# A change to a kernel

A Trainium2 kernel in raw Bass. Each change is traced through the code before it is run; then its result is given, and at the end why.

## The inputs

From the reference program:

~~~python
kernel_name = 'mk_gnn_resnorm_d4_gnn_r8_47b7a5'
~~~

The reference program's inputs, by name, type and shape:

~~~text
x: float32 [12500, 64]
src: int32 [412500]
dst: int32 [412500]
edge_attr_32: float32 [412500, 32]
edge_type_64: int32 [412500]
edge_weight1: float32 [412500, 1]
L0_gnn_basis: float32 [64, 64, 64]
L0_gnn_comp: float32 [64, 64]
L0_gnn_bias: float32 [64]
L0_gnn_res_w: float32 [64, 64]
L0_gnn_res_b: float32 [64]
L0_gnn_gamma: float32 [64]
L0_gnn_beta: float32 [64]
L1_gnn_W1: float32 [64, 128]
L1_gnn_b1: float32 [128]
L1_gnn_W2: float32 [128, 64]
L1_gnn_b2: float32 [64]
L2_gnn_mW1: float32 [160, 128]
L2_gnn_mb1: float32 [128]
L2_gnn_mW2: float32 [128, 64]
L2_gnn_mb2: float32 [64]
L2_gnn_uW1: float32 [128, 128]
L2_gnn_ub1: float32 [128]
L2_gnn_uW2: float32 [128, 64]
L2_gnn_ub2: float32 [64]
~~~

## The kernel

This version passes the check below. Parts that the changes do not touch are left out, as marked.

~~~python
import numpy as np
import concourse.bass as bass
from concourse import mybir
from contextlib import ExitStack
F32 = mybir.dt.float32
I32 = mybir.dt.int32
BF16 = mybir.dt.bfloat16
ALU = mybir.AluOpType
ACT = mybir.ActivationFunctionType
AX = mybir.AxisListType
N = 12500
E = 412500
# ... lines 13 to 16 left out
K = 24
KB = 26
EB = K * P
NB = 135
NR = 64
NQ = K // 4
ACCW = NP + P
NPAD = NB * EB - E
KL = -(-E // P) - (NB - 1) * K
FAR = 1 << 20
NCH = NB * K
MW = 4 * K + 1
# ... lines 29 to 33 left out
MA = 5 * KA + 1
# ... lines 35 to 45 left out
def build(nc, x, xT, meta, metaA, dstp, d0, d0s, jrow, half, dstr, wgt, efT, base, basa, ident, iota, basis, compT, l0v, res_wT,
          W1, l1b1, W2, l1b2, mW1, mb1, mW2, mb2, uW1, ub1, uW2, ub2, out):
    ctx = ExitStack()
    with ctx:
# ... lines 50 to 84 left out
        mt = [sb(f"mt{j}", [P, MA], I32) for j in range(2)]
        ix = [sb(f"ix{j}", [P, KA], I32) for j in range(2)]
        rel = [sb(f"rel{j}", [P, K]) for j in range(2)]
        PT_ = ctx.enter_context(nc.psum_tensor("ps", [P, 4096], F32))
# ... lines 89 to 130 left out
        def at(b, n):
            return type(b) is int and b == n
        def reg(e, v):
            return v if type(v) is int else e.snap(v)
# ... lines 135 to 323 left out
        def typed_pass(sm, block, s):
# ... lines 325 to 348 left out
            wgt_ = [mt[j][:, MA - KA:MA].bitcast(F32) for j in range(2)]
            def two(v):
                return v.rearrange("p (s k) -> p s k", k=KA)
            def sync(e):
                def load(b, j):
                    e.dma_start(mt[j][:, :], metaA[b]).then_inc(sm[f"m{j}"], 16)
                def store(b, j, i):
                    if at(b, NA - 1):
                        e.wait_ge(sm[f"av{(TL - 1) % 3}"], copied(b, TL - 1))
                    else:
                        e.wait_ge(sm[f"av{(TR - 1) % 3}"], reg(e, copied(b, TR - 1)))
                    e.dma_start(Aj[j][i], aj[j]).then_inc(sm[f"o{j}"], 16)
                def turn(b, j, i):
                    if type(b) is not int or b + 2 < NA:
                        b = reg(e, b)
                        e.wait_ge(sm["pw"], reg(e, b + 1))
# ... lines 365 to 372 left out
            def gpsimd(e):
                def turn(b, j, i):
                    if not at(b, 0):
                        e.wait_ge(sm["pe"], reg(e, b))
                    e.wait_ge(sm["ix"], reg(e, b + 1))
# ... lines 378 to 383 left out
            def vector(e):
# ... lines 385 to 392 left out
                def prep(b, j, loaded, n):
                    e.wait_ge(sm[f"m{j}"], loaded)
                    nc.vector.scalar_tensor_tensor(out=ix[j][:, :], in0=mt[j][:, 0:KA], scalar=float(NR),
                                                   in1=mt[j][:, KA:2 * KA], op0=ALU.mult, op1=ALU.add).then_inc(sm["ix"], 1)
                    nc.vector.tensor_scalar(cl[j][:, 0:KA], mt[j][:, 0:KA], 7, None, ALU.logical_shift_right)
                    nc.vector.tensor_scalar(cl[j][:, KA:2 * KA], mt[j][:, 0:KA], P - 1, None, ALU.bitwise_and)
                    nc.vector.tensor_tensor(vw[j][:, 0:KA], mt[j][:, 2 * KA:3 * KA], mt[j][:, 3 * KA:4 * KA], ALU.subtract)
                    nc.vector.tensor_tensor(vw[j][:, KA:2 * KA], mt[j][:, 3 * KA + 1:4 * KA + 1], mt[j][:, 2 * KA:3 * KA],
                                            ALU.subtract)
                    nc.vector.tensor_tensor(rl[j][:, :], mt[j][:, 2 * KA:3 * KA], mt[j][:, 3 * KA:3 * KA + 1].to_broadcast([P, KA]),
# ... lines 403 to 421 left out
                def turn(b, j, i):
                    first, last, b = at(b, 0), at(b, NA - 1), reg(e, b)
                    n, c0, c1, c2 = reg(e, b + 1), reg(e, 3 * b), reg(e, 3 * b + 1), reg(e, 3 * b + 2)
# ... lines 425 to 431 left out
                    if not last:
                        prep(b + 1, 1 - j, 16 * (i + 1 + j), reg(e, b + 2))
# ... lines 434 to 454 left out
            def tensor(e):
                e.sem_inc(sm["pe"], 1)
                def turn(b, j, i):
                    first, last, b = at(b, 0), at(b, NA - 1), reg(e, b)
                    n, done = reg(e, b + 1), [reg(e, 3 * b + h) for h in range(4)]
# ... lines 460 to 480 left out
            def scalar(e):
                e.sem_inc(sm["o0"], 16)
                e.sem_inc(sm["o1"], 16)
                def turn(b, j, i):
                    done = [reg(e, 3 * b + h) for h in (1, 2, 3)]
# ... lines 486 to 494 left out
        def conv(table, tag, stores):
            def body(sm, block, s):
# ... lines 497 to 510 left out
                def load(e, h, b, j, i):
                    u = 2 * j + h
                    if type(b) is int:
# ... lines 514 to 530 left out
                def vector(e):
# ... lines 532 to 555 left out
                    def turn(b, j, i):
                        if type(b) is not int or b:
# ... lines 558 to 575 left out
                def tensor(e):
# ... lines 577 to 586 left out
                    def turn(b, j, i):
                        e.wait_ge(sm["ce"], 8 * b + 4)
                        for h in range(2):
                            e.wait_ge(sm[f"w{2 * j + h}"], 16 * i + 16)
                            for c in range(NT // 2):
                                t = NT // 2 * h + c
                                if type(b) is int and t % PT == 0:
# ... lines 594 to 597 left out
                            if h == 0 and (type(b) is not int or b):
# ... lines 599 to 617 left out
        def general(sm, table, typed, wide, stores=0):
# ... lines 619 to 627 left out
            def chunks(e, f):
                with e.Fori(0, NB, 1) as b:
                    with e.Fori(0, K, 1) as k:
                        f(b, k, b * K + k)
# ... lines 632 to 634 left out
            def sync(e):
# ... lines 636 to 642 left out
                def f(b, k, c):
                    e.wait_ge(sm["sk"], c + 1)
                    e.dma_start(mI, meta[b][:, 0:3 * K].rearrange("p (s k) -> p s k", k=K)[:, :, bass.ds(k, 1)],
# ... lines 646 to 649 left out
                e.wait_ge(sm["sk"], NB * K + 1)
# ... lines 651 to 695 left out
            def vector(e):
# ... lines 697 to 739 left out
                def g(t):
                    e.wait_ge(sm["st"], t + (NB * K + 1))
# ... lines 742 to 748 left out
        def ln_vector(e, link, sm, src, d, sq, pre=None):
# ... lines 750 to 1033 left out
                        e.wait_ge(sm["ep"], g - 1)
                        e.wait_ge(sm["eq"], g - 1)
                    for h in range(2):
                        for t in range(n):
                            last = nc.tensor.matmul(PS[2 + 2 * h + g % 2][:, t * P:(t + 1) * P],
                                                    xT2[g % 2][:, t * P:(t + 1) * P],
                                                    wA[:, h * P:(h + 1) * P], start=True, stop=True)
                        last.then_inc(sm["pp"], 1)
            @block.vector
            def _(e):
                link = chain(e, sm["d"])
                for v in (OH[1][:, 3000:3000 + P], wA[64:128, :], wB[64:128, :], wC[64:128, :]):
                    nc.vector.memset(v, 0.0).then_inc(sm["zq"], 1)
                for g, (t0, n) in enumerate(GRP):
                    e.wait_ge(sm["pe"], g + 1)
                    a = PS[g % 2][:, 0:n * P].rearrange("p (t f) -> p t f", f=P)[:, :, 0:64]
                    nc.vector.tensor_tensor(z3[:, t0:t0 + n, :], a, bc_f(dinv[:, t0:t0 + n], n, 64),
                                            ALU.mult).then_inc(sm["ev"], 1)
                e.wait_ge(sm["ev"], NG)
                e.wait_ge(sm["xb"], 1)
                def pre(p):
                    link(nc.vector.tensor_tensor(z3[:, PC[p], :], z3[:, PC[p], :], x3[:, PC[p], :], ALU.add))
                step = ln_vector(e, link, sm, z3, z3, sq3, pre)
                for p in range(NPC + 1):
                    step(p)
                e.wait_ge(sm["r"], 1)
                link(nc.vector.reciprocal(st2[:, :], st2[:, :]))
                for p in range(NPC):
                    nc.vector.tensor_tensor(x3[:, PC[p], :], z3[:, PC[p], :], bc_f(st2[:, PC[p]], PT),
                                            ALU.mult).then_inc(sm["tv"], 1)
                for g, (t0, n) in enumerate(GRP):
                    e.wait_ge(sm["pp"], 2 * g + 2)
                    if g >= 3:
                        e.wait_ge(sm[f"o{g % 3}"], 32 * (g // 3))
                    b = PS[4 + g % 2][:, 0:n * P].rearrange("p (t f) -> p t f", f=P)
                    nc.vector.tensor_tensor(pq[g % 3][:, 0:n, 128:256], b,
                                            bc_t(vec(V_MB1, 128), n, P), ALU.add).then_inc(sm["eq"], 1)
            @block.gpsimd
            def _(e):
                nc.gpsimd.tensor_tensor(x3, x3, bc_t(vec(V_B2), NT, 64), ALU.add).then_inc(sm["xb"], 1)
                e.wait_ge(sm["ev"], NG)
                nc.gpsimd.memset(acc[:, :], 0.0)
            @block.scalar
            def _(e):
                for p in range(NPC):
                    ln_scalar(e, sm, z3, sq3, p)
                roots(e, sm, 1, st2[:, :])
                def xcopy(g):
                    n = GRP[g][1]
                    e.wait_ge(sm["xt"], g + 1)
                    if g >= 2:
                        e.wait_ge(sm["pp"], 2 * g - 2)
                    nc.scalar.activation(xT2[g % 2][0:64, 0:n * P], PS[g % 2][0:64, 0:n * P], ACT.Copy).then_inc(sm["xc"], 1)
                xcopy(0)
                for g, (t0, n) in enumerate(GRP):
                    if g + 1 < NG:
                        xcopy(g + 1)
                    e.wait_ge(sm["pp"], 2 * g + 1)
                    if g >= 3:
                        e.wait_ge(sm[f"o{g % 3}"], 32 * (g // 3))
                    b = PS[2 + g % 2][:, 0:n * P].rearrange("p (t f) -> p t f", f=P)
                    nc.scalar.activation(pq[g % 3][:, 0:n, 0:128], b, ACT.Copy).then_inc(sm["ep"], 1)
        def wide(sm, block, s):
            HR, ST = 96, 3
            C = K // ST
            HK, NH, SW = K // 2, K * P // 2, C * P
            oh = [OH[j][:, 0:K * P // 2].bitcast(BF16).rearrange("p (k n) -> p k n", n=P) for j in range(2)]
            gv = [G[j][:, 0:K * P].rearrange("p (k n) -> p k n", n=P) for j in range(2)]
            parts = [v.bitcast(BF16) for v in (OH[0][:, K * P // 2:K * P // 2 + 3 * SW // 2],
                                               OH[1][:, K * P // 2:K * P // 2 + 3 * SW // 2], Z[:, K * P:K * P + 3 * SW // 2])]
            part = [v.rearrange("p (c s f) -> p s c f", c=C, s=3) for v in parts]
            te = [Z[:, 0:K * P], s.enter_context(nc.sbuf_tensor("te", [P, K * P], F32))[:, :]]
            dr = s.enter_context(nc.sbuf_tensor("dr", [HR, K * P], I32))
            total = s.enter_context(nc.sbuf_tensor("total", [P, P], F32))
            qw = [[s.enter_context(nc.sbuf_tensor(f"qw{j}{h}", [P, P], F32)) for h in range(2)] for j in range(2)]
            step = [PT_[:, SW * q:SW * (q + 1)] for q in range(ST)]
            step3 = [v.rearrange("p (c f) -> p c f", f=P) for v in step]
            ag = PS[6][:, 0:3 * P]
            ioP, col, turned = PS[7][:, 0:P], PS[7][0:HR, P:P + 2], PS[6][:, 3 * P:4 * P]
            def sync(e):
# ... lines 1114 to 1128 stand in the diff
                for j in range(2):
                    e.wait_ge(sm[f"m{j}"], 16 * (NB // 2 + 1 - j))
                    e.wait_ge(sm[f"f{j}"], 48 * (NB // 2 + 1 - j))
                e.wait_ge(sm["dq"], 16 * NB)
            def gpsimd(e):
                def turn(b, j, i):
                    if not at(b, 0):
                        e.wait_ge(sm["x2"], reg(e, b))
                    e.wait_ge(sm[f"m{j}"], 16 * i + 16)
                    e.sem_inc(sm["pool"], 1)
                    for k in range(KL if at(b, NB - 1) else K):
                        e.indirect_dma_start(gv[j][:, k, :], None, Pd,
                                             bass.IndirectOffsetOnAxis(ap=mt[j][:, k:k + 1], axis=0)
                                             ).then_inc(sm[f"g{j}"], 16)
                short_blocks(e, turn, NB)
            def vector(e):
                e.sem_inc(sm["x2"], 1)
                nc.vector.tensor_copy(ioP, io[:, :]).then_inc(sm["io"], 1)
                def prep(j, loaded, n, row):
                    e.wait_ge(sm[f"m{j}"], loaded)
                    nc.vector.tensor_scalar(col, mt[j][0:HR, 3 * K:4 * K].rearrange("p (h k) -> p h k", h=2)[:, :, 0],
                                            pcol[0:HR, :], None, ALU.add)
                    nc.vector.tensor_tensor(rel[j][:, 0:K], mt[j][:, 2 * K:3 * K],
                                            mt[j][:, 3 * K:3 * K + 1].to_broadcast([P, K]), ALU.subtract).then_inc(sm["rel"], 1)
                    e.wait_ge(sm["rel"], n)
                    e.wait_ge(sm["dq"], row)
                    nc.vector.tensor_tensor(te[j][0:HR, :].rearrange("p (h n) -> p h n", h=2),
                                            dr[:, :].rearrange("p (h n) -> p h n", h=2),
                                            col.unsqueeze(2).to_broadcast([HR, 2, NH]), ALU.is_equal).then_inc(sm["ot"], 1)
                def targets(j):
                    nc.vector.tensor_tensor(oh[j], bc_t(ioP, K, P), bc_f(rel[j][:, 0:K], K, P),
                                            ALU.is_equal).then_inc(sm["oh"], 1)
                def gather(q, j, n):
                    e.wait_ge(sm[f"p{q}"], n)
                    nc.vector.tensor_tensor(step[q], step[q], G[j][:, SW * q:SW * (q + 1)], ALU.add).then_inc(sm[f"x{q}"], 1)
                def middle(q, n):
                    e.wait_ge(sm[f"hi{q}"], n)
                    nc.vector.scalar_tensor_tensor(out=step3[q], in0=step3[q], scalar=0.0, in1=part[q][:, 0], op0=ALU.max,
                                                   op1=ALU.subtract).then_inc(sm[f"y{q}"], 1)
                def low(q, n):
                    e.wait_ge(sm[f"c{q}"], n)
                    nc.vector.tensor_tensor(part[q][:, 2], step3[q], part[q][:, 1], ALU.subtract).then_inc(sm[f"o{q}"], 1)
                def add_parts(b):
                    e.wait_ge(sm["ag"], b)
                    nc.vector.tensor_reduce(total[:, :], ag.rearrange("p (s f) -> p f s", s=3), AX.X,
                                            ALU.add).then_inc(sm["sm"], 1)
                def add(b, n):
                    at = e.value_load(basei[0:1, bass.ds(b, 1)], min_val=0, max_val=N)
                    e.wait_ge(sm["tr"], n)
                    dst = acc[:, bass.ds(at, P)]
                    nc.vector.tensor_tensor(dst, dst, turned, ALU.add).then_inc(sm["acc"], 1)
                def turn(b, j, i):
                    first, last, b = at(b, 0), at(b, NB - 1), reg(e, b)
                    n = reg(e, b + 1)
                    if not last:
                        prep(1 - j, 16 * (i + 1 + j), reg(e, b + 2), 16 * b + 32)
                    e.wait_ge(sm[f"g{j}"], 16 * K * i + 16 * (KL if last else K))
                    gather(0, j, n)
                    if last:
                        middle(0, n)
                        add_parts(b)
                        add(b - 1, b)
                        low(0, n)
                        return
                    gather(1, j, n)
                    middle(0, n)
                    gather(2, j, n)
                    if not first:
                        add_parts(b)
                    middle(1, n)
                    if not first:
                        add(b - 1, b)
                    low(0, n)
                    middle(2, n)
                    low(1, n)
                    low(2, n)
                    targets(1 - j)
                e.wait_ge(sm["io"], 1)
                prep(0, 16, 1, 16)
                targets(0)
                short_blocks(e, turn, NB)
                add_parts(NB)
                add(NB - 1, NB)
            def scalar(e):
                def load(b, j):
                    for h in range(2):
                        at = e.value_load(halfi[0:1, bass.ds(2 * b + h, 1)], min_val=0, max_val=N)
                        e.dma_start(qw[j][h][0:HR, :], Qd[bass.ds(at, HR), :]).then_inc(sm[f"f{j}"], 16)
                def high(q, n):
                    e.wait_ge(sm[f"x{q}"], n)
                    nc.scalar.activation(part[q][:, 0], step3[q], ACT.Relu).then_inc(sm[f"hi{q}"], 1)
                def middle(q, n):
                    e.wait_ge(sm[f"y{q}"], n)
                    nc.scalar.activation(part[q][:, 1], step3[q], ACT.Copy).then_inc(sm[f"c{q}"], 1)
                def turn(b, j, i):
                    n = reg(e, b + 1)
                    high(0, n)
                    if at(b, NB - 1):
                        middle(0, n)
                        return
                    high(1, n)
                    middle(0, n)
                    high(2, reg(e, b + 2))
                    middle(1, n)
                    middle(2, n)
                    if type(b) is not int or b + 2 < NB:
# ... lines 1235 to 1238 left out
            def tensor(e):
# ... lines 1240 to 1245 left out
                def agg(j, q, chunks=K):
# ... lines 1247 to 1256 left out
                def turn(b, j, i):
                    first, last, b = at(b, 0), at(b, NB - 1), reg(e, b)
                    nxt = 1 if at(b, NB - 2) else 0 if last else ST
                    n = reg(e, b + 1)
                    if not first:
                        turned_sum(b)
                    for q in range(1 if last else ST):
                        e.wait_ge(sm[f"o{q}"], n)
                        agg(j, q, KL if last else K)
# ... lines 1266 to 1271 left out
                e.wait_ge(sm["ot"], 1)
# ... lines 1273 to 1426 left out
        edge_phase(["m0", "m1", "f0", "f1", "dq", "w", "io", "ot", "oh", "rel", "pool", "ag", "tr", "sm", "acc"] + [
# ... lines 1428 to 1430 left out
def _blocks(a, fill, NB=NB, K=K):
    full = np.empty(((NB + 2) * K * P,), a.dtype)
    full[:E], full[E:] = a.reshape(-1), fill
    return full.reshape(NB + 2, K, P).transpose(0, 2, 1)
def kernel(**inputs):
# ... lines 1436 to 1451 left out
    d0 = np.full((max((NB + 2) * K, (NA + 2) * KA) + 1,), N, np.int32)
    d0[:-(-E // P)] = g["dst"][::P]
    d0a = np.stack([d0[KA * b:KA * b + KA + 1] for b in range(NA + 2)])
    d0b = np.stack([d0[K * b:K * b + K + 1] for b in range(NB + 2)])
    arrays = {
        "x": xp.reshape(NT, P, 64).transpose(1, 0, 2).reshape(P, NT * 64),
        "xT": xp.T,
        "meta": np.concatenate([src, typ, dst, np.broadcast_to(d0b[:, None, :], (NB + 2, P, K + 1))], axis=2),
# ... lines 1460 to 1462 left out
        "half": d0[None, :(NB + 2) * K:K // 2],
# ... lines 1464 to 1468 left out
        "efT": ef.reshape(NB + 2, K, P, 32).transpose(0, 3, 1, 2),
# ... lines 1470 to 1501 left out
~~~

## The check

Each version is built for the chip and then run in the instruction-level simulator with its race detector on. The run must end, and the outputs must be finite and agree with the reference within bounds. A version can fail by a data race, a semaphore race, a deadlock, NaN or inf, wrong values, a read of memory that it has not written, or a refusal by the build. The simulator fills memory that was never written with NaN and refuses most reads of bytes that still belong to an earlier tile.

## Change 1, to the kernel above

~~~diff
--- before.py
+++ after.py
@@ -1114,15 +1114,21 @@
                 for j in range(2):
                     for h in range(2):
                         e.dma_start(qw[j][h][HR:P, :], mW1[128:160, :]).then_inc(sm["w"], 16)
+                def indices(b, j):
+                    e.dma_start(mt[j][:, 0:MW], meta[b]).then_inc(sm[f"m{j}"], 16)
                 def load(b, j):
-                    e.dma_start(mt[j][:, 0:MW], meta[b]).then_inc(sm[f"m{j}"], 16)
                     e.dma_start(dr[:, :], dstr[b].to_broadcast([HR, K * P])).then_inc(sm["dq"], 16)
                     e.dma_start(te[j][HR:P, :], efT[b].rearrange("f c n -> f (c n)")).then_inc(sm[f"f{j}"], 16)
                 def turn(b, j, i):
                     if type(b) is not int or b + 2 < NB:
+                        e.wait_ge(sm[f"g{j}"], 16 * K * i + 16 * K)
+                        e.wait_ge(sm["rel"], reg(e, b + 1))
+                        indices(b + 2, j)
                         e.wait_ge(sm["x2"], reg(e, b + 2))
                         load(b + 2, j)
+                indices(0, 0)
                 load(0, 0)
+                indices(1, 1)
                 e.wait_ge(sm["ot"], 1)
                 load(1, 1)
                 short_blocks(e, turn, NB)
~~~

### Trace

1. The diff has four parts.
   - `indices(b, j)` is new. It holds the DMA of `meta[b]` into `mt[j][:, 0:MW]`, adding 16 to `m{j}`.
   - `load` loses that DMA and keeps `dr` (on `dq`) and `te[j][HR:P]` (on `f{j}`).
   - `turn` gains waits on `g{j}` and `rel`, then `indices(b + 2, j)`, ahead of the old `x2` wait.
   - The start issues `indices(0, 0)`, `load(0, 0)`, `indices(1, 1)`, waits for `ot`, and issues `load(1, 1)`.

2. Numbers. NB = 135 and K = 24. `prep(1 - j, 16 * (i + 1 + j), ...)` fits b = 2i + j. KL = 3223 - 3216 = 7. The turn acts for b up to 132, so the short block 134 is never waited on by the new `g{j}` line. At b = 0 the wait is g0 >= 384; at b = 61 (j = 1, i = 30), g1 >= 11904; at b = 132 (i = 66), g0 >= 25728. Vector's wait for a full block uses the same expression.

3. Can the early write of `mt[j]` overtake a gather's index read? Block b issues 24 indirect DMAs, each adding 16 to `g{j}`. No later gather on this semaphore exists yet, because block b + 2 first needs `m{j}` at 16i + 32, which only `indices(b + 2, j)` supplies. The count 384(i + 1) is therefore the full total. By the Trainium skill's DMA page, a full increment means all the data has landed, so every index has been consumed. The wait closes this.

4. Can it overtake Vector? `prep` for block b reads `mt[j]` twice: `tensor_scalar(col, mt[j][0:HR, 3 * K:4 * K]...)`, then the subtraction that increments `rel`. `prep(0)` gives 1, and turn b - 1 gives b + 1. Sync waits for b + 1, so the subtraction for b has completed. Does that cover the `col` read, which has no increment? It stands directly before the subtraction on the same engine. The Trainium skill calls VectorE's queue strict FIFO; an unheld instruction may start early, but the later one consumes its input behind the earlier. Besides, `.then_inc(sm["rel"], 1)` followed by `e.wait_ge(sm["rel"], n)` is what makes `col` readable for the comparison. The read is over before `rel` rises. The comparison itself reads `dr` and `col`, not `mt`; `targets` reads `rel[j]`, not `mt`.

5. Are there other readers of `mt[j]`? The printed Scalar helpers use `halfi`, `qw`, `step3` and `part`. Some Tensor and Scalar lines are left out; nothing printed shows them touching an int32 index tile, and no verdict is drawn from them.

6. Did the old `m{j}` wait carry an `x2` guarantee that is now lost? Pool waits itself: `e.wait_ge(sm["x2"], reg(e, b))`. For block b + 2 that is x2 >= b + 2; with the initial increment this means `gather(2, ...)` of block b is done, so `G[j]` is free, and `pool` is incremented only afterwards. Vector's `prep` for b + 2 runs in its turn b + 1, after its own `gather(2, j, n)` of b. That gather waited for `p2`, the last step of block b, before `te[j]` is rewritten. `dr` still loads after x2 >= b + 2, beyond the comparison of b + 1, which stands at the start of Vector's turn b. No protection was lost.

7. Can a wait on `m{j}` be met by the wrong increments? Waits for 16i + 16 stand on Pool before the gathers and on Vector before the `rel` increment. Both precede the next DMA through the new waits, so only one DMA per `m{j}` is in flight. The final targets are 16 * 68 for j = 0 and 16 * 67 for j = 1; the issued blocks are 68 and 67.

8. Is there a cycle? Turn 0: g0 reaches 384 once Pool sees m0 = 16, with x2 = 1 satisfying its turn 1 too; `rel` = 1 comes from `prep(0)`, which needs m0 and dq = 16, both issued at the start. Middle turn b = 61: gathers of 61 need x2 >= 61, which Vector reaches by finishing `gather(2)` of 59, and the index row of 61, issued by Sync in turn 59. `rel` = 62 comes from Vector's turn 60, needing dq = 16 * 62, issued by Sync in turn 59. Neither depends on Sync's turn 61. Both new waits were already implied by the old x2 >= b + 2, since `gather(2)` of b follows Vector's `g{j}` wait and `prep(b)`. No cycle is added. At b = 133 and 134 the turn does nothing.

9. Startup: `indices(1, 1)` moves before the `ot` wait and writes only `mt[1]`, which nothing printed in this phase reads before m1. `load(1, 1)` still waits before overwriting `dr`. The DMA's shape, queue and tile are those of the removed line, and no space is added.

10. Weighing: no fault was found. The riskiest access is the early overwrite of `mt[j]` while block b is being computed; `e.wait_ge(sm[f"g{j}"], 16 * K * i + 16 * K)` with the `rel` wait closes it. The residual risk is in the unprinted lines. The forecast is a pass.

Verdict before the run: it passes the check (chance of passing: 91 in 100).

### Result

The version failed with a data race.

~~~text
RaceCondition: Single-core race (core 0)
WRITE(ps) without proper synchronization with prior op READ(ps) which is DVE instruction #6026, but this WRITE is only synchronized with DVE instructions through #6025.
Prior Instruction I-13543 : DVE TensorTensor wait:S[dq]>=16 out=[dt.float32@Z_set:[[6370, 96], [1, 3072]]] in=[dt.int32@dr_set:[[3072, 96], [1, 3072]], dt.float32@ps_set+3712:[[4096, 96], [1, 2], [0, 1536]]] op=AluOpType.is_equal  update:S[ot]++1
Current Instruction I-13546 : DVE TensorScalarPtr wait:S[m1]>=16 out=[dt.float32@ps_set+3712:[[4096, 96], [1, 2]]] in=[dt.int32@mt1_set+72:[[126, 96], [12, 2]], dt.float32@pcol_set:[[1, 96], [1, 1]]] op0=AluOpType.add reverse0=False op1=AluOpType.bypass reverse1=False apply_transpose=False is_tensor_scalar_addr=False is_scalar_tensor_tensor=False is_tensor_tensor_scan=False negate_second_output=False 
~~~

## Trying a fix

DVE I-13546 writes `col` (`ps_set+3712`, `PS[7][0:HR, P:P+2]`) in turn 0's `prep(1, ...)`. DVE I-13543, the `is_equal` of `prep(0, 16, 1, 16)`, reads that `col` and increments `ot`. The write waits only for m1 >= 16. Before the change Sync waited for ot >= 1 before the `meta` DMA of block 1, so m1 carried the comparison's completion. `indices(1, 1)` now precedes that wait. The `rel` wait precedes the comparison and cannot cover it. Vector needs its own `ot` wait before `short_blocks`; this keeps the early index load. From turn 1 on, the previous turn's `middle(0, n)` waits `hi0`, which Scalar raises after `x0`, itself behind the preceding `prep`. Only startup lacks this cover, so the turns' `prep` needs no further wait.

~~~diff
--- before.py
+++ after.py
@@ -1213,4 +1213,5 @@
                 prep(0, 16, 1, 16)
                 targets(0)
+                e.wait_ge(sm["ot"], 1)
                 short_blocks(e, turn, NB)
                 add_parts(NB)
~~~

The new wait orders I-13543's read of `col` before turn 0 rewrites it. The awaited increment comes from an instruction already issued that needs only dq >= 16, so no cycle arises. The second `ot` increment belongs to `prep(1)`, behind this wait, so its count is not raced. No space is added. The remaining risk is a left-out reader that relied on m1 or `pool` implying `ot` at startup. Chance of passing: 88 in 100.

The patched version passed the check.

The run confirms that Vector's `ot` wait closes the race on `col`; the patched version was not run on a chip. The patch cures the fault and keeps `indices(1, 1)` early. The wait could also stand before the write of `col` in `prep`, for a count of `n - 1`. The forecast's "needs only dq >= 16" names the comparison's own wait; the `io`, `m0` and `rel` waits that precede it must be met too, and none of them depends on the new wait.

## Why change 1 failed

The rule comes from the message: the checker wants proper synchronization, a wait or an explicit drain, even between a read and a later write on VectorE. Before the change, Sync's wait ahead of `load(1, 1)` supplied it. The Trainium skill calls VectorE's queue strict FIFO and gives a measured same-engine read-after-write hazard, which one intervening operation removes. Here the order is a read and then a write, and `targets(0)` stands between them. That harm on a chip is unlikely is an inference from this; it was not run on a chip.

The trace in hindsight. Step 9 stopped short. That `indices(1, 1)` "writes only `mt[1]`, which nothing printed in this phase reads before m1" is true, but it checked the bytes that the DMA writes, not what its semaphore releases. Following `m1` into `prep` shows the write of the single-buffered `col`.

Step 6 asked about a lost guarantee only for `x2`, and its "No protection was lost" is false: `m1` no longer implied `ot` >= 1. Listing what each `m1` increment used to stand behind would have shown it.

Step 8 also errs: `rel` = 1 and `rel` = 62 do not need the `dq` counts it names, 16 and 16 * 62, because each subtraction stands before its own `e.wait_ge(sm["dq"], row)`; `rel` = 62 needs only the earlier count 16 * 61, from the `prep` before it. Its finding of no added cycle survives. In step 4, that a later instruction consumes its input behind the earlier one is the trace's own inference from the FIFO order. Its count of `rel` is right. Step 10 placed the residual risk in the unprinted lines, but the race lay between printed ones.

To carry over. When a DMA is hoisted above a wait, follow its completion semaphore to every waiter, and check whether a write there, here the shared `col`, had relied on the skipped wait, the first trip included.
